# Pacing of the GpSimd scatters: a two-deep window for every batch and a short idle memset after each indirect DMA

A Trainium2 kernel in raw Bass, reviewed for correctness before it was run.

## The reference

~~~python
import numpy as np
import jax
import jax.numpy as jnp
def _softmax(x, axis=-1):
    return jax.nn.softmax(x, axis=axis)
def _gelu(x):
    return jax.nn.gelu(x, approximate=True)
def _silu(x):
    return jax.nn.silu(x)
def _sigmoid(x):
    return jax.nn.sigmoid(x)
def _layernorm(x, axis=-1, eps=1e-05):
    m = jnp.mean(x, axis=axis, keepdims=True)
    v = jnp.var(x, axis=axis, keepdims=True)
    return (x - m) / jnp.sqrt(v + eps)
def _scatter_add(tgt, idx, src, axis=0):
    return tgt.at[idx].add(src)
def _segment_sum(src, seg, n):
    return jax.ops.segment_sum(src, seg, n)
kernel_name = 'mk_sandwich_d1_jaxref_r8_afa092'
def setup_inputs(seed: int=0):
    np.random.seed(seed)
    _w = jnp.asarray
    def _L0_attn_setup():
        import jax, jax.numpy as jnp
        import numpy as np
        B, S, E, H = (4, 512, 128, 16)
        D = E // H
        def _phi(x):
            return jax.nn.elu(x) + 1.0
        key = jax.random.key(seed)
        k1, k2, k3 = jax.random.split(key, 3)
        x = jax.random.normal(k1, (B, S, E), dtype=jnp.float32)
        W_qkv = jax.random.normal(k2, (E, 3 * E), dtype=jnp.float32) * E ** (-0.5)
        b_qkv = jnp.zeros((3 * E,), dtype=jnp.float32)
        W_proj = jax.random.normal(k3, (E, E), dtype=jnp.float32) * E ** (-0.5)
        b_proj = jnp.zeros((E,), dtype=jnp.float32)
        return {'x': x, 'W_qkv': W_qkv, 'b_qkv': b_qkv, 'W_proj': W_proj, 'b_proj': b_proj}
    _L0_attn_in = _L0_attn_setup()
    def _L0_ffn_setup():
        import jax, jax.numpy as jnp
        import numpy as np
        EPS = 1e-05
        LN_EPS = 1e-05
        NUM_EXPERTS = 8
        TOP_K = 2
        HIDDEN = 128
        INTER = 256
        def _swiglu(x, wg, wu, wd):
            return jax.nn.silu(x @ wg) * (x @ wu) @ wd
        key = jax.random.key(seed)
        ks = jax.random.split(key, 10)
        B, S, H, I, E = (8, 512, HIDDEN, INTER, NUM_EXPERTS)
        std_h = 1.0 / np.sqrt(H)
        std_i = 1.0 / np.sqrt(I)
        return {'x': jax.random.normal(ks[0], (B, S, H), dtype=jnp.float32), 'ln_scale': jnp.ones((H,), dtype=jnp.float32), 'ln_bias': jnp.zeros((H,), dtype=jnp.float32), 'gate_w': jax.random.normal(ks[1], (E, H), dtype=jnp.float32) * 0.01, 'Wg': jax.random.normal(ks[2], (E, H, I), dtype=jnp.float32) * std_h, 'Wu': jax.random.normal(ks[3], (E, H, I), dtype=jnp.float32) * std_h, 'Wd': jax.random.normal(ks[4], (E, I, H), dtype=jnp.float32) * std_i, 'sWg': jax.random.normal(ks[5], (H, I), dtype=jnp.float32) * std_h, 'sWu': jax.random.normal(ks[6], (H, I), dtype=jnp.float32) * std_h, 'sWd': jax.random.normal(ks[7], (I, H), dtype=jnp.float32) * std_i}
    _L0_ffn_in = _L0_ffn_setup()
    _d = {'L0_attn_x': _L0_attn_in['x'], 'L0_attn_W_qkv': _L0_attn_in['W_qkv'], 'L0_attn_b_qkv': _L0_attn_in['b_qkv'], 'L0_attn_W_proj': _L0_attn_in['W_proj'], 'L0_attn_b_proj': _L0_attn_in['b_proj'], 'L0_ffn_ln_scale': _L0_ffn_in['ln_scale'], 'L0_ffn_ln_bias': _L0_ffn_in['ln_bias'], 'L0_ffn_gate_w': _L0_ffn_in['gate_w'], 'L0_ffn_Wg': _L0_ffn_in['Wg'], 'L0_ffn_Wu': _L0_ffn_in['Wu'], 'L0_ffn_Wd': _L0_ffn_in['Wd'], 'L0_ffn_sWg': _L0_ffn_in['sWg'], 'L0_ffn_sWu': _L0_ffn_in['sWu'], 'L0_ffn_sWd': _L0_ffn_in['sWd']}
    _x0 = _d['L0_attn_x']
    _d['L0_attn_x'] = jax.random.normal(jax.random.fold_in(jax.random.key(seed), 1), (8, 1024, 128), dtype=_x0.dtype)
    del _x0
    return _d
def reference(L0_attn_x, L0_attn_W_qkv, L0_attn_b_qkv, L0_attn_W_proj, L0_attn_b_proj, L0_ffn_ln_scale, L0_ffn_ln_bias, L0_ffn_gate_w, L0_ffn_Wg, L0_ffn_Wu, L0_ffn_Wd, L0_ffn_sWg, L0_ffn_sWu, L0_ffn_sWd):
    def _L0_attn_ref(x, W_qkv, b_qkv, W_proj, b_proj):
        import jax, jax.numpy as jnp
        import numpy as np
        B, S, E, H = (4, 512, 128, 16)
        D = E // H
        def _phi(x):
            return jax.nn.elu(x) + 1.0
        b, s, _ = x.shape
        qkv = (x @ W_qkv + b_qkv).reshape(b, s, 3, H, D)
        q, k, v = (qkv[:, :, 0], qkv[:, :, 1], qkv[:, :, 2])
        pq, pk = (_phi(q), _phi(k))
        kv = jnp.einsum('bshd,bshm->bhmd', pk, v)
        z = 1.0 / (jnp.einsum('bshd,bhd->bsh', pq, pk.sum(axis=1)) + 1e-06)
        attn = jnp.einsum('bshd,bhmd,bsh->bshm', pq, kv, z)
        attn = attn.reshape(b, s, H * D)
        _proj = attn @ W_proj + b_proj
        return attn
    def _L0_ffn_ref(x, ln_scale, ln_bias, gate_w, Wg, Wu, Wd, sWg, sWu, sWd):
        import jax, jax.numpy as jnp
        import numpy as np
        EPS = 1e-05
        LN_EPS = 1e-05
        NUM_EXPERTS = 8
        TOP_K = 2
        HIDDEN = 128
        INTER = 256
        def _swiglu(x, wg, wu, wd):
            return jax.nn.silu(x @ wg) * (x @ wu) @ wd
        B, S, H = x.shape
        xf = x.reshape(-1, H)
        mu = jnp.mean(xf, axis=-1, keepdims=True)
        var = jnp.var(xf, axis=-1, keepdims=True)
        xn = (xf - mu) * jax.lax.rsqrt(var + LN_EPS) * ln_scale + ln_bias
        logits = xn @ gate_w.T
        probs = jax.nn.softmax(logits, axis=-1)
        tk_probs, tk_idx = jax.lax.top_k(probs, TOP_K)
        tk_probs = tk_probs / (jnp.sum(tk_probs, axis=-1, keepdims=True) + EPS)
        onehot = tk_idx[..., None] == jnp.arange(NUM_EXPERTS)[None, None, :]
        w = jnp.sum(tk_probs[..., None] * onehot.astype(tk_probs.dtype), axis=1)
        out = _swiglu(xf, sWg, sWu, sWd)
        for e in range(NUM_EXPERTS):
            out = out + w[:, e:e + 1] * _swiglu(xf, Wg[e], Wu[e], Wd[e])
        return out.reshape(B, S, H)
    x = L0_attn_x
    x = x + _layernorm(_L0_attn_ref(_layernorm(x, axis=-1), L0_attn_W_qkv, L0_attn_b_qkv, L0_attn_W_proj, L0_attn_b_proj), axis=-1)
    x = x + _layernorm(_L0_ffn_ref(_layernorm(x, axis=-1), L0_ffn_ln_scale, L0_ffn_ln_bias, L0_ffn_gate_w, L0_ffn_Wg, L0_ffn_Wu, L0_ffn_Wd, L0_ffn_sWg, L0_ffn_sWu, L0_ffn_sWd), axis=-1)
    return x
_drawn_inputs = setup_inputs
def setup_inputs(seed=0):
    import zlib
    import numpy as np
    out = dict(_drawn_inputs(seed))
    spreads = {'L0_attn_b_qkv': (0.0, 0.1),
     'L0_attn_b_proj': (0.0, 0.1),
     'L0_ffn_ln_scale': (1.0, 0.2),
     'L0_ffn_ln_bias': (0.0, 0.1)}
    factors = {}
    for name, (base, spread) in spreads.items():
        noise = np.random.default_rng([zlib.crc32(name.encode()), seed]).standard_normal(out[name].shape)
        drawn = base * np.exp(spread * noise) if base else spread * noise
        out[name] = jnp.asarray(drawn.astype(out[name].dtype))
    for name, factor in factors.items():
        out[name] = (out[name] * factor).astype(out[name].dtype)
    return out
~~~

## The kernel before

This version passed the check below.

Parts that the change does not touch are left out, as marked.

~~~python
import concourse.bass as bass
from concourse import mybir
from contextlib import ExitStack
import itertools
import math
P = 128
E = 128
B, S = 8, 1024
NT = S // P
HEADS, D = 16, 8
INTER = 256
IC = INTER // P
NE = 8
TOK = B * S
W = 2 * P
CAP = TOK + W
ROW = E + 16
UNITS = 2 * TOK // W + NE
SLOTS = NE * CAP + NE * W
PADS = 2 * (NE * W + NE * W)
TILES = 2
WSLOTS = 4
XDEEP = 4
ROW_AT = 3
SLOTS_C = 4
LANES = 4
C_ADD_AT = (9, 14)
C_HELD_ADD_AT = (5, 11)
C_SCALE_ADD_AT = (3, 8)
C_GROUPS = ((0, 1, 8), (1, 2, 8), (3, 2, 8), (5, 2, 6), (7, 1, 4))
C_HELD = 3
QU = 8
GROUPS = UNITS // QU
HALF = QU // 2
HALVES = UNITS // HALF
YB = 4
STORED_FIRST = 2
FIRST = 5
WINDOW = 2
N1 = 32
LAST = 2 * TOK // W + NE - 1
N2 = UNITS - N1
J1 = N1 // QU
SEG = 3 * NE
FIRST_DONE = 48
SECOND_DONE = 64
LN_EPS = 1e-5
EPS = 1e-5
SHIFT = 17
WARM = 24
PHI_NEXT_AT = (20, 23)
PHI_1_AT = (5, 9, 13, 16, 20)
THIRD = 0.375
U_REST = 4
X_STATS_AT = (18, 19, 21, 23, 32, 33, 34, 35)
PHI_AT = (13, 16, 20, 22, 24, 26, 31)
WEIGHTS_AT = (3, 4, 5, 6, 7)
ROUTER_AT = tuple(range(47, 63))
PRODUCTS_AT = (44, 51, 62, 70)
SLOTS_AT = (63, 64, 65, 66)
RANK_AT = 4
FIRST_XNORM = 4
STAGES = 7
LATE = 2
STRAND = 6
SPLIT_STEP = 45
SEVENTH = B - 2
RANKS_OF = {5: SEVENTH, 21: B - 1}
T_AT = (14, 16)
LOGITS_AT = 18
COUNT_AT = 24
X_AHEAD = 3
SLOTS7_FROM = 5
MAIN_FROM = 5
ROUTER_FROM = 18
WEIGHTS_FROM = 21
SLOTS_FROM = 22
TABLE_FROM = 24
U_AFTER = 12
UT_AFTER = (14, 16)
EXP_AFTER = {4: SEVENTH, 20: B - 1}
SCATTER_AFTER = (4, 20)
MID = 8
PADS_AFTER = 26
TABLE2_BY = 27
ROWS_AT = 28
LATE_PRODUCTS_AT = (3, 6, 8, 11)
LATE_NORMS = 3
TABLE1_AT = tuple(range(1, 36, 2))
C_LOAD_AT = (51, 53, 55, 57, 59)
C_FROM = 53
C_STRAND = 3
C_NORM_FROM = {0: 62, 1: 67}
C_NORM_STEP = 2
PACK_AT = 5
XNT_AT = 6
Q_AT = 6
XN_TILES = {1: range(0, 4), 2: range(4, 6), 4: range(6, 8)}
EXP_AT = 5
KEEP = 2 * NT * E + NT
def program(nc, x, w_qkv, b_qkv, w_proj, b_proj, ln_scale, ln_bias, gate_w, wg, wu, wd, swg, swu, swd, out):
    f32, f32r, bf16, i32 = mybir.dt.float32, mybir.dt.float32r, mybir.dt.bfloat16, mybir.dt.int32
    ALU, ACT, AX = mybir.AluOpType, mybir.ActivationFunctionType, mybir.AxisListType
    ds = bass.ds
    x_v = x.rearrange("b (p t) f -> b p (t f)", t=NT)
    out_v = out.rearrange("b (p t) f -> b p (t f)", t=NT)
    wgu_dram = nc.dram_tensor("wgu_dram", (NE, P, 2 * INTER), f32, kind="Internal").ap()
    slots_dram = nc.dram_tensor("slots_dram", (SLOTS, ROW), f32, kind="Internal").ap()
    routed_dram = nc.dram_tensor("routed_dram", (2 * TOK + PADS, E), f32, kind="Internal").ap()
    routed_v = routed_dram[0:2 * TOK, :].rearrange("(b p t) f -> b p (t f)", b=B, p=P)
    ctx = ExitStack()
    with ctx:
        def sb(name, shape, dt=f32):
            return ctx.enter_context(nc.sbuf_tensor(name, shape, dt))
        def pb(name):
            return ctx.enter_context(nc.psum_tensor(name, [P, 512], f32))
        def sem(name):
            return ctx.enter_context(nc.semaphore(name))
        wqkv = sb("wqkv", [P, 3 * E])
        wgu = [sb("wgu_slots", [P, NE, 2 * INTER]), sb("pair_rows", [P, NE, 2 * INTER])]
        wdn = sb("wdn", [P, NE, IC * E])
        swgu = sb("swgu", [P, 2 * INTER])
        swdn = sb("swdn", [P, IC * E])
        ident = sb("ident", [P, P])
        ones = sb("ones", [P, P])
        ones_bf = sb("ones_bf", [P, 512], bf16)
        tri = sb("tri", [P, P], bf16)
        head_mask = sb("head_mask", [P, HEADS])
        bias3 = sb("bias3", [P, 3 * E])
        bias_bf = sb("bias_bf", [P, 3 * E], bf16)
        bias_part = sb("bias_part", [P, 3 * E], bf16)
        bias_acc = sb("bias_acc", [P, 3 * E])
        gate_t = sb("gate_t", [P, NE])
        gate_s = sb("gate_s", [P, NE])
        gate_c = sb("gate_c", [P, NE])
        gate_b = sb("gate_b", [P, NE])
        ln_sc = sb("ln_sc", [P, 1])
        ln_bi = sb("ln_bi", [P, 1])
        ln_bi_w = sb("ln_bi_w", [P, P])
        minus1 = sb("minus1", [P, 1])
        warm = sb("warm", [P, 1])
        rank_of = sb("rank_of", [P, NE])
        region = sb("region", [P, NE])
        tok2 = sb("tok2", [P, B * NT])
        powers = sb("powers", [P, QU])
        lower8 = sb("lower8", [P, NE, NE])
        unit_no = sb("unit_no", [P, UNITS])
        pad_rows = sb("pad_rows", [P, TILES * NE, ROW])
        keep = sb("keep", [P, B, KEEP])
        gu_stage = keep[:, B - 2:B, 0:NE // 2 * 2 * INTER]
        u_rows_ = sb("u_rows", [P, 2, NT, ROW])
        u_row = [u_rows_[:, i, :, :] for i in range(2)]
        slot_i = [sb(f"slot_i{i}", [P, 2 * NT], i32) for i in range(2)]
        spare_rows = keep[:, 4:6, :].rearrange("p b n -> p (b n)")[:, 0:TILES * NE * ROW].rearrange("p (e n) -> p e n", n=ROW)
        xn = sb("xn", [P, NT, ROW])
        xnT = sb("xnT", [P, S])
        q_e = sb("q_e", [P, 2, 512])
        k_e = sb("k_e", [P, 4, 2, E])
        pqT = sb("pqT", [P, S])
        pk = sb("pk", [P, NT, E])
        v1 = sb("v1", [P, NT, ROW])
        kvm = sb("kvm", [P, E + HEADS])
        att = sb("att", [P, NT, E])
        eps_z = sb("eps_z", [P, 2, HEADS], bf16)
        zr = sb("zr", [P, 2, 2, HEADS])
        nb_r = [sb(f"nb_r{i}", [P, 2 * NT]) for i in range(2)]
        uT = sb("uT", [P, S])
        st_a = sb("st_a", [P, NT, 6])
        st_r = [sb(f"st_r{i}", [P, 2 * NT, 6]) for i in range(2)]
        sum_a, gap_a, mean_a = (sb(f"{i}_a", [P, NT]) for i in ("sum", "gap", "mean"))
        sum_r, gap_r, mean_r, var_r = (sb(f"{i}_r", [P, 2 * NT]) for i in ("sum", "gap", "mean", "var"))
        ve_a, nt_a, r_a = (sb(f"{i}_a", [P, NT]) for i in ("ve", "nt", "r"))
        ve_r, nt_r = sb("ve_r", [P, 3 * NT]), sb("nt_r", [P, 3 * NT])
        r_r = [sb(f"r_r{i}", [P, 3 * NT]) for i in range(2)]
        r_4 = sb("r_4", [P, NT])
        ve = sb("ve", [P, 2 * NT])
        nt_ = sb("nt_", [P, 2 * NT])
        lg = sb("lg", [P, NT, NE])
        lg2 = sb("lg2", [P, NT, NE])
        cand = sb("cand", [P, NT, NE])
        oh1 = sb("oh1", [P, NT, NE])
        oh2 = sb("oh2", [P, NT, NE])
        oh_bf = sb("oh_bf", [P, NT, NE], bf16)
        total = sb("total", [P, NE])
        total_new = sb("total_new", [P, NE])
        total_bf = sb("total_bf", [P, NE], bf16)
        m1 = sb("m1", [P, NT])
        m2 = sb("m2", [P, NT])
        i2 = sb("i2", [P, NT])
        r_in = sb("r_in", [P, NT, NE + 1])
        r_exp = sb("r_exp", [P, NT, NE + 1])
        esum = sb("esum", [P, NT])
        den = sb("den", [P, NT])
        pos = sb("pos", [P, NT, NE])
        slot_f = sb("slot_f", [P, 2 * NT])
        act_s = sb("act_s", [P, 2, 512])
        hid_s = sb("hid_s", [P, 2, 2, 512])
        act_g = [act_s[:, 0, :], act_s[:, 1, :], q_e[:, 0, :], q_e[:, 1, :]]
        hid = hid_s[:, :, :, :].rearrange("p a c n -> p (a c) n")
        xb = [xn, v1]
        yb = [pk, pqT[:, :].rearrange("p (t n) -> p t n", n=E),
              wgu[0][:, WSLOTS:WSLOTS + 2, :].rearrange("p e n -> p (e n)").rearrange("p (t n) -> p t n", n=E), att]
        xbT = sb("xbT", [P, XDEEP, W])
        yi = sb("yi", [P, 2 * YB, NT], i32)
        other = sb("other", [P, 2 * YB, NT])
        yw = sb("yw", [P, 2 * YB, NT])
        cnt = sb("cnt", [P, NE])
        cnt2 = sb("cnt2", [P, NE])
        tl_i = sb("tl_i", [P, 2 * NE], i32)
        tl_s = sb("tl_s", [P, 2 * NE], i32)
        tl = sb("tl", [P, 2 * NE])
        tl_2 = sb("tl_2", [P, 2 * NE])
        tl8 = sb("tl8", [P, NE, NE])
        cum = sb("cum", [P, NE])
        gain = sb("gain", [P, NE])
        through = sb("through", [P, 1 + NE])
        expert_key = sb("expert_key", [P, NE])
        lower = sb("lower", [P, SEG, SEG])
        length = sb("length", [P, SEG])
        terms = sb("terms", [P, SEG, SEG])
        ends = sb("ends", [P, 1 + SEG])
        starts = sb("starts", [P, 1 + SEG])
        key = sb("key", [P, 1 + SEG])
        gain_seg = sb("gain_seg", [P, SEG])
        first_row = sb("first_row", [P, N2])
        past = sb("past", [P, N2 * SEG])
        pk_sum = sb("pk_sum", [P, UNITS])
        pk_i = sb("pk_i", [P, UNITS], i32)
        unit_row = sb("unit_row", [P, UNITS], i32)
        unit_e = sb("unit_e", [P, 2 + UNITS])
        unit_ei = sb("unit_ei", [P, UNITS], i32)
        own_terms = sb("own_terms", [P, GROUPS, QU])
        own_f = sb("own_f", [P, GROUPS])
        own_i = sb("own_i", [P, GROUPS], i32)
        before_i = sb("before_i", [P, GROUPS], i32)
        unit_pack = sb("unit_pack", [P, GROUPS], i32)
        unit_ef = sb("unit_ef", [P, UNITS])
        unit_w = sb("unit_w", [P, UNITS], i32)
        unit_word = sb("unit_word", [P, UNITS], i32)
        pad_f = sb("pad_f", [P, NE])
        pad_i = sb("pad_i", [P, NE], i32)
        shift = sb("shift", [P, 2, 2 * NT])
        st_c = sb("st_c", [P, 2 * NT, 6])
        r_c = sb("r_c", [P, 2, 2 * NT])
        bank_t = [pb("bank_t0"), pb("bank_t1")]
        bank_p = [pb("bank_p0"), pb("bank_p1")]
        bank_g = [pb("bank_g0"), pb("bank_g1")]
        bank_h = [pb("bank_h0"), pb("bank_h1")]
        ring = [bank_g[0], bank_h[0], bank_g[1], bank_h[1]]
        w_loaded, sw_loaded, ew_loaded = sem("w_loaded"), sem("sw_loaded"), sem("ew_loaded")
        x_loaded = [sem("x_loaded0"), sem("x_loaded1")]
        consts = sem("consts")
        spares = sem("spares")
        w_out = sem("w_out")
        w_in = [sem(f"w_in{i}") for i in range(WSLOTS)]
        spare_in = sem("spare_in")
        setup = sem("setup")
        setup_ps = sem("setup_ps")
        zero_rows, bias_set, xn_dve = sem("zero_rows"), sem("bias_set"), sem("xn_dve")
        attn_ps, xnT_ps, q_ps, kv_ps, sum_ps = sem("attn_ps"), sem("xnT_ps"), sem("q_ps"), sem("kv_ps"), sem("sum_ps")
        uT_ps, logit_ps, rank_ps = sem("uT_ps"), sem("logit_ps"), sem("rank_ps")
        gate_ps, up_ps, y_ps, xbT_ps = sem("gate_ps"), sem("up_ps"), sem("y_ps"), sem("xbT_ps")
        cnt_ps = sem("cnt_ps")
        sgate_ps, sup_ps, sy_ps = sem("sgate_ps"), sem("sup_ps"), sem("sy_ps")
        xnT_sb, q_exp, kv_exp, uT_sb, r_done = sem("xnT_sb"), sem("q_exp"), sem("kv_exp"), sem("uT_sb"), sem("r_done")
        xbT_sb = sem("xbT_sb")
        ssilu, sy_sb = sem("ssilu"), sem("sy_sb")
        silu, y_sb = sem("silu"), sem("y_sb")
        y_normed = sem("y_normed")
        norm_done = sem("norm_done")
        u_dve, u_act, xn_act = sem("u_dve"), sem("u_act"), sem("xn_act")
        logit_read, rank_read = sem("logit_read"), sem("rank_read")
        dve = sem("dve")
        sp_passed = sem("sp_passed")
        dve_passed, pool_passed = sem("dve_passed"), sem("pool_passed")
        att_sb, pq_sb, pk_sb, kvm_sb = sem("att_sb"), sem("pq_sb"), sem("pk_sb"), sem("kvm_sb")
        x1_done = sem("x1_done")
        r_ready, oh_ready, slots_ready, rc_ready = sem("r_ready"), sem("oh_ready"), sem("slots_ready"), sem("rc_ready")
        hid_sb, yi_sb = sem("hid_sb"), sem("yi_sb")
        shid_sb = sem("shid_sb")
        pads_ready, table_ready = sem("pads_ready"), sem("table_ready")
        res_ready = sem("res_ready")
        lane_out = [sem("lane_out0"), sem("lane_out1"), sem("lane_out2"), sem("lane_out3")]
        pads_in = sem("pads_in")
        xb_in = [sem(f"xb_in{i}") for i in range(QU)]
# ... lines 286 to 325 left out
        def _(sp):
# ... lines 327 to 372 left out
                i = n % QU
                sp.dma_start(xb[i // HALF][:, TILES * (i % HALF):TILES * (i % HALF) + TILES, :],
                             rows_of_units[ds(at, 1), :, :, :].rearrange("n p t f -> (n p) t f")).then_inc(xb_in[i], 16)
            def first_weights(n):
                load_weights(n, sp.value_load(unit_ei[0:1, n:n + 1], min_val=0, max_val=NE - 1))
            def first_rows(n):
                at = sp.value_load(unit_row[0:1, n:n + 1], min_val=0, max_val=(SLOTS // W - 1) << ROW_AT)
                load_unit(n, (at >> ROW_AT).with_bounds(min_val=0, max_val=SLOTS // W - 1))
            def load_pads():
                sp.wait_ge(pads_ready, 1)
                for e in range(NE):
                    row = sp.value_load(pad_i[0:1, e:e + 1], min_val=0, max_val=NE * CAP - W)
                    sp.dma_start(slots_dram[ds(row, W), :].rearrange("(p t) n -> p (t n)", t=TILES),
                                 pad_rows[:, TILES * e:TILES * e + TILES, :].rearrange("p t n -> p (t n)")).then_inc(pads_in, 16)
            def load_pair(b):
                if b >= SLOTS_C:
                    sp.wait_ge(pair_read, b - SLOTS_C + 1)
                sp.dma_start(pair(b).rearrange("p t c n -> p (t c n)"), routed_v[b, :, :]).then_inc(pair_in[b % SLOTS_C], 16)
            def load_last_pair():
                sp.wait_ge(pair_read, B - SLOTS_C)
                for done, at in ((pair_in[(B - 1) % SLOTS_C], slice(0, NT * E)), (pair_in_2, slice(NT * E, 2 * NT * E))):
                    sp.dma_start(pair(B - 1).rearrange("p t c n -> p (t c n)")[:, at], routed_v[B - 1, :, at]).then_inc(done, 16)
            def store(b):
                sp.wait_ge(res_ready, b + 1)
                sp.dma_start(out_v[b, :, :], kept(b, 0, NT * E)).then_inc(stored, 16)
            def store_last():
                mid = NT // 2 * E
                for i, (a, z) in enumerate(((mid, 2 * mid), (0, mid))):
                    sp.wait_ge(res_ready, B + i)
                    sp.dma_start(out_v[B - 1, :, a:z], kept(B - 1, a, z)).then_inc(stored, 16)
            sp.wait_ge(table_ready, 1)
            sp.wait_ge(w_out, 32)
            for n in range(WSLOTS):
                first_weights(n)
            for lane in lane_out:
                sp.wait_ge(lane, 16 * (2 * NT // LANES) * FIRST)
            sp.wait_ge(xnT_ps, 2 * B)
            for n in range(HALF):
                first_rows(n)
            sp.wait_ge(sum_ps, B)
            for n in range(HALF, QU):
                first_rows(n)
            for n in range(LAST - WSLOTS):
                sp.wait_ge(up_ps, n + 1)
                if n + WSLOTS == N1:
                    sp.wait_ge(table_ready, 2)
                number = load_word(n)
                load_weights(n + WSLOTS, (number & (NE - 1)).with_bounds(min_val=0, max_val=NE - 1))
                if n == PADS_AFTER:
                    load_pads()
                if n % HALF == 0:
                    sp.wait_ge(yi_sb, n // HALF + 1)
                if n + QU < N1 or N1 <= n < LAST - QU:
                    load_unit(n + QU, (number >> ROW_AT).with_bounds(min_val=0, max_val=SLOTS // W - 1))
                if n == ROWS_AT:
                    sp.wait_ge(pads_in, 16 * NE)
                    for lane in lane_out:
                        sp.wait_ge(lane, 16 * (2 * NT // LANES) * B)
                if n in (ROWS_AT, ROWS_AT + 1):
                    half = N1 + (n - ROWS_AT) * HALF
                    for i in range(half, half + HALF):
                        first_rows(i)
                if n == C_LOAD_AT[0]:
                    for place in y_out:
                        for done in place:
                            sp.wait_ge(done, 16 * HALF * (FIRST_DONE // HALF // YB))
                if n in C_LOAD_AT:
                    load_pair(C_LOAD_AT.index(n))
            for place in y_out:
                for done in place:
                    sp.wait_ge(done, 16 * HALF * (SECOND_DONE // HALF // YB))
            for b in range(FIRST, B - 1):
                load_pair(b)
            for b in range(STORED_FIRST):
                store(b)
            for place in range(YB):
                for done in y_out[place]:
                    sp.wait_ge(done, 16 * len([n for n in range(LAST) if n // HALF % YB == place]))
            load_last_pair()
            for b in range(STORED_FIRST, B - 1):
                store(b)
            store_last()
            sp.wait_ge(stored, 16 * (B + 1))
        @block.gpsimd
        def _(pool):
            g = nc.gpsimd
            n = [0]
            def link(ins):
                n[0] += 1
                ins.then_inc(setup, 1)
            link(g.memset(ident[:, :], 0.0))
            link(g.memset(ones[:, :], 1.0))
            link(g.memset(ones_bf[:, :], 1.0))
            link(g.memset(tri[:, :], 1.0))
            link(g.memset(head_mask[:, :], 1.0))
            link(g.memset(lower8[:, :, :], 1.0))
            link(g.memset(lower[:, :, :], 1.0))
            link(g.memset(through[:, 0:1], 0.0))
            link(g.memset(ends[:, 0:1], 0.0))
            link(g.memset(starts[:, SEG:SEG + 1], float(NE * ((1 << SHIFT) + CAP))))
            for i in range(2):
                link(g.memset(u_row[i][:, :, E + 4:ROW], 0.0))
            link(g.memset(v1[:, :, E:E + 1], 1.0))
            link(g.memset(total[:, :], 0.0))
            link(g.memset(total_bf[:, :], 0.0))
            link(g.iota(rank_of[:, :], [[-1, NE]], base=NE, channel_multiplier=0, allow_small_or_imprecise_dtypes=True))
            for e in range(NE):
                link(g.memset(region[:, e:e + 1], float(e * CAP)))
            for e in range(NE):
                link(g.memset(expert_key[:, e:e + 1], float(e * ((1 << SHIFT) + CAP))))
            link(g.iota(first_row[:, :], [[W, N2]], base=0, channel_multiplier=0, allow_small_or_imprecise_dtypes=True))
            for i in range(QU):
                link(g.memset(powers[:, i:i + 1], float(NE ** i)))
            link(g.memset(unit_e[:, 0:2], 0.0))
            link(g.iota(tok2[:, :].rearrange("p (b t) -> p b t", b=B), [[2 * S, B], [2, NT]], base=0, channel_multiplier=2 * NT, allow_small_or_imprecise_dtypes=True))
            link(g.iota(unit_no[:, :], [[1, UNITS]], base=0, channel_multiplier=0, allow_small_or_imprecise_dtypes=True))
            pool.wait_ge(setup, n[0])
            link(g.affine_select(out=ident[:, :], in_=ident[:, :], compare_op=ALU.not_equal, fill=1.0, base=0, pattern=[[-1, P]], channel_multiplier=1))
            link(g.affine_select(out=tri[:, :], in_=tri[:, :], compare_op=ALU.is_gt, fill=0.0, base=0, pattern=[[1, P]], channel_multiplier=-1))
            link(g.affine_select(out=lower8[:, :, :], in_=lower8[:, :, :], compare_op=ALU.is_ge, fill=0.0, base=0, pattern=[[1, NE], [-1, NE]], channel_multiplier=0))
            link(g.affine_select(out=lower[:, :, :], in_=lower[:, :, :], compare_op=ALU.is_ge, fill=0.0, base=0, pattern=[[1, SEG], [-1, SEG]], channel_multiplier=0))
            link(g.affine_select(out=head_mask[:, :], in_=head_mask[:, :], compare_op=ALU.is_ge, fill=0.0, base=0, pattern=[[-D, HEADS]], channel_multiplier=1))
            pool.wait_ge(setup, n[0])
            g.affine_select(out=head_mask[:, :], in_=head_mask[:, :], compare_op=ALU.is_ge, fill=0.0, base=D - 1, pattern=[[D, HEADS]], channel_multiplier=-1).then_inc(consts, 1)
            pool.wait_ge(zero_rows, 2)
            link(g.iota(spare_rows[:, :, E:E + 1], [[2, TILES * NE], [0, 1]], base=2 * TOK + 2 * NE * W, channel_multiplier=2 * TILES * NE, allow_small_or_imprecise_dtypes=True))
            link(g.iota(pad_rows[:, :, E:E + 1], [[2 * P, TILES * NE], [0, 1]], base=2 * TOK, channel_multiplier=2, allow_small_or_imprecise_dtypes=True))
            pool.wait_ge(setup, n[0])
            pool.sem_inc(spares, 1)
            pool.wait_ge(ew_loaded, 16 * (4 + NE))
            def scatter(k, par):
                pool.wait_ge(slots_ready, k + 1)
                for i in range(2 * NT):
                    t, c = divmod(i, 2)
                    at = k * 2 * NT + i
                    if (i % LANES if k < FIRST else i) == 0 and at:
                        for lane in lane_out:
                            pool.wait_ge(lane, 16 * (at // LANES))
                    if k >= FIRST and i >= WINDOW:
                        pool.wait_ge(lane_out[(at - WINDOW) % LANES], 16 * ((at - WINDOW) // LANES + 1))
                    g.indirect_dma_start(slots_dram, bass.IndirectOffsetOnAxis(ap=slot_i[par][:, c * NT + t:c * NT + t + 1], axis=0),
                                         u_row[par][:, t, :], None).then_inc(lane_out[i % LANES], 16)
            def scatter_y(n):
                h, k = n // HALF, n % HALF
                if k == 0:
                    pool.wait_ge(yi_sb, h + 1)
                for t in range(TILES):
                    pool.wait_ge(y_sb, TILES * n + t + 1)
                    at = TILES * k + t
                    g.indirect_dma_start(routed_dram, bass.IndirectOffsetOnAxis(ap=yi[:, h % (2 * YB), at:at + 1], axis=0), yb[h % YB][:, at, :], None).then_inc(y_out[h % YB][t], 16)
            for k in range(SEVENTH):
                scatter(k, k % 2)
            for n in range(SCATTER_AFTER[0]):
                scatter_y(n)
            scatter(SEVENTH, SEVENTH % 2)
            for n in range(*SCATTER_AFTER):
                scatter_y(n)
            scatter(B - 1, (B - 1) % 2)
            for n in range(SCATTER_AFTER[1], LAST):
                scatter_y(n)
        @block.tensor
        def _(pe):
            mm = nc.tensor.matmul
            pe.wait_ge(consts, 1)
            def gate_sums():
                pe.wait_ge(setup_ps, 1)
                mm(bank_h[0][:, 0:NE], ones[:, :], gate_s[:, :], start=True, stop=True)
                mm(bank_h[0][:, NE:2 * NE], ln_bi_w[:, :], gate_t[:, :], start=True, stop=True).then_inc(setup_ps, 1)
            def attn(k):
                pe.wait_ge(kvm_sb, k + 1)
                pe.wait_ge(pq_sb, 2 * k + 2)
                pe.wait_ge(pk_sb, 4 * k + 4)
                for i in range(4):
                    bank = attn_bank(k, i)
                    if k == 0 and i == 3:
                        pe.wait_ge(setup_ps, 3)
                    if i == 3 and has(k - 2):
                        pe.wait_ge(sy_sb, 2 * (k - 1))
                    for h in range(2):
                        t = 2 * i + h
                        mm(bank[:, 256 * h:256 * h + E + HEADS], pqT[:, t * P:(t + 1) * P], kvm[:, :], start=h == 0, stop=False)
                    sums = bank[:, :].rearrange("p (h n) -> p h n", h=2)[:, :, E:E + HEADS]
                    mm(sums, ones_bf[:, 0:P], eps_z[:, :, :], start=False, stop=True).then_inc(attn_ps, 1)
            def transpose_xn(f):
                pe.wait_ge(xn_act, of(f, 1, 1))
                for i in range(2):
                    if f == 0 and i == 1:
                        pe.wait_ge(xn_dve, 1)
                    if has(f - 2):
                        if i == 0:
                            pe.wait_ge(uT_sb, of(f, 2, -2))
                        else:
                            pe.wait_ge(rank_read, f - 1)
                    elif has(f - 1):
                        if i == 0:
                            pe.wait_ge(kvm_sb, f)
                        else:
                            pe.wait_ge(xnT_sb, 2 * f)
                    for t in range(4 * i, 4 * i + 4):
                        last = nc.tensor.transpose(bank_t[i][:, (t % 4) * P:(t % 4 + 1) * P], xn[:, t, 0:E], ident[:, :])
                    last.then_inc(xnT_ps, 1)
            def queries(f):
                for i in range(2):
                    pe.wait_ge(xnT_sb, of(f, 2, i + 1))
                    if not is_int(f) or f > 0:
                        pe.wait_ge(att_sb, of(f, 4, i - 1))
                    if f == 0:
                        mm(bank_p[i][:, :], wqkv[:, 0:E], xnT[:, i * 512:(i + 1) * 512], start=True, stop=False)
                        pe.wait_ge(bias_set, 1)
                        mm(bank_p[i][:, :], bias_bf[:, 0:E], ones_bf[:, :], start=False, stop=True).then_inc(q_ps, 1)
                    else:
                        mm(bank_p[i][:, :], bias_bf[:, 0:E], ones_bf[:, :], start=True, stop=False)
                        mm(bank_p[i][:, :], wqkv[:, 0:E], xnT[:, i * 512:(i + 1) * 512], start=False, stop=True).then_inc(q_ps, 1)
            def keys_values(f):
                if f == 1:
                    pe.wait_ge(setup_ps, 3)
                if has(f - 2):
                    pe.wait_ge(shid_sb, 4 * (f - 1))
                for i in range(4):
                    if i == 3:
                        pe.wait_ge(pq_sb, 2 * f + 1)
                    for h in range(2):
                        t = 2 * i + h
                        o = kv_bank(f, i)[:, 256 * h:256 * h + 256]
                        mm(o, ones_bf[:, 0:P], bias_bf[:, E:3 * E], start=True, stop=False)
                        last = mm(o, xnT[:, t * P:(t + 1) * P], wqkv[:, E:3 * E], start=False, stop=True)
                    last.then_inc(kv_ps, 1)
            def key_sums(f):
                for t in range(NT):
                    if t % 2 == 0:
                        pe.wait_ge(pk_sb, of(f, 4, t // 2 + 1))
                    last = mm(bank_t[0][:, 0:E + 1], pk[:, t, :], v1[:, t, 0:E + 1], start=t == 0, stop=t == NT - 1)
                last.then_inc(sum_ps, 1)
            def shared(m, par, stage, tiles=range(4)):
                half = 1 if stage in (3, 5, 6) else 0
                H = m * 2 + half
                k = par * 2 + half
                first = is_int(m) and m == 0 and half == 0
                def gate_up(c, which):
                    bank = ring[(k + 2 * c + which) % 4]
                    last = mm(bank[:, :], swgu[:, which * INTER + c * P:which * INTER + (c + 1) * P], uT_at(m)[:, half * 512:(half + 1) * 512], start=True, stop=True)
                    last.then_inc(sup_ps if which else sgate_ps, 1)
                if first and stage == 0:
                    pe.wait_ge(setup_ps, 3)
                if stage in (0, 3):
                    pe.wait_ge(uT_sb, of(m, 2, half + 1))
                    if half:
                        pe.wait_ge(shid_sb, of(m, 4, 1))
                    gate_up(0, 0)
                if stage in (1, 3):
                    if half:
                        pe.wait_ge(ssilu, of(m, 4, 2))
                    gate_up(0, 1)
                if stage in (2, 5):
                    if stage == 2 and not late(m):
                        pe.wait_ge(att_sb, of(m, 4, 7))
                    gate_up(1, 0)
                    if stage == 2 and not late(m):
                        pe.wait_ge(att_sb, of(m, 4, 8))
                    if not first:
                        pe.wait_ge(sy_sb, of(m, 2, half))
                    gate_up(1, 1)
                if stage in (4, 6):
                    pe.wait_ge(shid_sb, of(m, 4, 2 * half + 2))
                    for t in tiles:
                        for c in range(IC):
                            last = mm(ring[k % 4][:, t * P:(t + 1) * P], hid_s[:, half, c, t * P:(t + 1) * P], swdn[:, c * E:(c + 1) * E], start=c == 0, stop=c == IC - 1)
                    if t == 3:
                        last.then_inc(sy_ps, 1)
            def transpose_u(k, par, uses):
                for i in uses:
                    pe.wait_ge(u_act if i else u_dve, of(k, 1, 1))
                    if i == 1 and has(k + 1):
                        pe.wait_ge(kvm_sb, of(k, 1, 2))
                    if i == 1 and k == B - 1:
                        pe.wait_ge(uT_sb, 2 * k + 1)
                    for t in range(4 * i, 4 * i + 4):
                        last = nc.tensor.transpose(u_bank(k, i)[:, (t % 4) * P:(t % 4 + 1) * P], u_row[par][:, t, 0:E], ident[:, :])
                    last.then_inc(uT_ps, 1)
            def logits(k):
                for t in range(NT):
# ... lines 654 to 657 left out
            def ranks(m):
                pe.wait_ge(oh_ready, of(m, 1, 1))
                o = bank_t[1]
                if m in (FIRST, B - 1):
                    mm(o[:, 128:128 + NE], ones_bf[:, 0:P], total_bf[:, :], start=True, stop=True)
                oh = oh_bf[:, :, :].rearrange("p t e -> p (t e)")
# ... lines 664 to 801 left out
        def _(act):
            A = nc.scalar.activation
# ... lines 804 to 958 left out
        def _(dv):
# ... lines 960 to 1016 left out
            link(v.memset(bias_bf[:, :], 0.0))
            rest = 1e-6 / 32
            for p in range(0, P, 32):
                mantissa, power = math.frexp(rest)
                part = math.ldexp(round(mantissa * 256) / 256, power)
                inc(v.memset(eps_z[p:p + 32, :, :], part))
                rest -= part
            wait()
            def weights_setup():
# ... lines 1026 to 1108 left out
            def norms(k, g, par):
# ... lines 1110 to 1121 left out
                if k is not None and (not is_int(k) or k >= 2):
                    for lane in lane_out:
                        dv.wait_ge(lane, 16 * (2 * NT // LANES) * (k - 1))
                    dv.sem_inc(dve_passed, 1)
                v.scalar_tensor_tensor(out=nb_r[par][:, a:z], in0=mean_r[:, a:z], scalar=-0.5, in1=r_r[par][:, NT + a:NT + z], op0=ALU.mult, op1=ALU.mult).then_inc(norm_done, 1)
# ... lines 1127 to 1216 left out
            def slots(m, par):
                dv.wait_ge(rank_ps, of(m, 1, 1))
                wait(total_at[0])
                if m == FIRST:
                    v.tensor_copy(cnt[:, :], bank_t[1][:, 128:128 + NE]).then_inc(count1, 1)
                if m == B - 1:
# ... lines 1223 to 1386 left out
            def step(s, par):
                phis = phi_1 if s == 1 else phi(s) if has(s) else nothing()
                side = [(phis, PHI_1_AT if s == 1 else PHI_AT),
# ... lines 1390 to 1393 left out
                        (products(s - 1, 1 - par) if has(s - 1) and not late(s - 1) else nothing(), PRODUCTS_AT),
                        (table1() if s == FIRST + 2 else nothing(), TABLE1_AT)]
                if is_int(s) and s == 0:
                    for _ in side[0][0]:
# ... lines 1398 to 1577 left out
            assert not pieces
            rest = last_stage()
            held = False
            for n_ in range(N1, LAST):
                unit(n_)
                for _ in range(C_STRAND):
                    if n_ >= C_FROM and not held:
                        held = next(rest)
            for _ in rest:
                pass
_INS = ['L0_attn_x', 'L0_attn_W_qkv', 'L0_attn_b_qkv', 'L0_attn_W_proj', 'L0_attn_b_proj', 'L0_ffn_ln_scale',
        'L0_ffn_ln_bias', 'L0_ffn_gate_w', 'L0_ffn_Wg', 'L0_ffn_Wu', 'L0_ffn_Wd', 'L0_ffn_sWg', 'L0_ffn_sWu', 'L0_ffn_sWd']
def kernel(**inputs):
    import numpy as _np
    import concourse.bacc as _bacc
    from concourse import mybir as _mybir
    from concourse.bass_utils import run_bass_kernel_spmd as _run
    nc = _bacc.Bacc("TRN2", target_bir_lowering=False, num_devices=1)
    arrays, args = {}, []
    for name in _INS:
        a = _np.ascontiguousarray(inputs[name])
        arrays[f"in_{name}"] = a
        args.append(nc.dram_tensor(f"in_{name}", a.shape, _mybir.dt.from_np(a.dtype), kind="ExternalInput").ap())
    args.append(nc.dram_tensor("out_dram", (B, S, E), _mybir.dt.float32, kind="ExternalOutput").ap())
# ... lines 1602 to 1605 left out
~~~

## The change

The change spaces out the indirect DMAs that GpSimd issues. Every batch's slot scatter now uses the two-deep window that only batches from `FIRST` on used before, in place of groups of four. After each scatter in `scatter` and `scatter_y`, GpSimd also clears a small scratch tile `idle` of 160 bytes per partition, which acts as a fixed pause before the next descriptor generation. The data moved and the semaphore totals stay the same.

~~~diff
--- before.py
+++ after.py
@@ -23,8 +23,9 @@
 XDEEP = 4
 ROW_AT = 3
 SLOTS_C = 4
 LANES = 4
+REST = 160
 C_ADD_AT = (9, 14)
 C_HELD_ADD_AT = (5, 11)
 C_SCALE_ADD_AT = (3, 8)
 C_GROUPS = ((0, 1, 8), (1, 2, 8), (3, 2, 8), (5, 2, 6), (7, 1, 4))
@@ -151,8 +152,9 @@
         u_rows_ = sb("u_rows", [P, 2, NT, ROW])
         u_row = [u_rows_[:, i, :, :] for i in range(2)]
         slot_i = [sb(f"slot_i{i}", [P, 2 * NT], i32) for i in range(2)]
         spare_rows = keep[:, 4:6, :].rearrange("p b n -> p (b n)")[:, 0:TILES * NE * ROW].rearrange("p (e n) -> p e n", n=ROW)
+        idle = sb("idle", [P, REST], mybir.dt.uint8)
         xn = sb("xn", [P, NT, ROW])
         xnT = sb("xnT", [P, S])
         q_e = sb("q_e", [P, 2, 512])
         k_e = sb("k_e", [P, 4, 2, E])
@@ -499,28 +501,32 @@
             link(g.iota(pad_rows[:, :, E:E + 1], [[2 * P, TILES * NE], [0, 1]], base=2 * TOK, channel_multiplier=2, allow_small_or_imprecise_dtypes=True))
             pool.wait_ge(setup, n[0])
             pool.sem_inc(spares, 1)
             pool.wait_ge(ew_loaded, 16 * (4 + NE))
+            def rest():
+                g.memset(idle[:, :], 0)
             def scatter(k, par):
                 pool.wait_ge(slots_ready, k + 1)
                 for i in range(2 * NT):
                     t, c = divmod(i, 2)
                     at = k * 2 * NT + i
-                    if (i % LANES if k < FIRST else i) == 0 and at:
+                    if i == 0 and at:
                         for lane in lane_out:
                             pool.wait_ge(lane, 16 * (at // LANES))
-                    if k >= FIRST and i >= WINDOW:
+                    if i >= WINDOW:
                         pool.wait_ge(lane_out[(at - WINDOW) % LANES], 16 * ((at - WINDOW) // LANES + 1))
                     g.indirect_dma_start(slots_dram, bass.IndirectOffsetOnAxis(ap=slot_i[par][:, c * NT + t:c * NT + t + 1], axis=0),
                                          u_row[par][:, t, :], None).then_inc(lane_out[i % LANES], 16)
+                    rest()
             def scatter_y(n):
                 h, k = n // HALF, n % HALF
                 if k == 0:
                     pool.wait_ge(yi_sb, h + 1)
                 for t in range(TILES):
                     pool.wait_ge(y_sb, TILES * n + t + 1)
                     at = TILES * k + t
                     g.indirect_dma_start(routed_dram, bass.IndirectOffsetOnAxis(ap=yi[:, h % (2 * YB), at:at + 1], axis=0), yb[h % YB][:, at, :], None).then_inc(y_out[h % YB][t], 16)
+                    rest()
             for k in range(SEVENTH):
                 scatter(k, k % 2)
             for n in range(SCATTER_AFTER[0]):
                 scatter_y(n)
~~~

## The check

The check is the build for the chip, then a run in the instruction-level simulator with its race detector on. The run must end, and the outputs must be finite and agree with the reference within bounds. The ways it can end:

A. it passes
B. a data race: two accesses to the same memory (SBUF, PSUM or DRAM) that nothing orders, a PSUM bank conflict among them
C. a semaphore race: a wait that different increments can meet, or an increment or clear that is not ordered with a wait and can change what the wait sees
D. deadlock or hang: instructions wait on each other for ever, whether the build finds the cycle, the simulator stops, or the run times out
E. NaN or inf turns up in an output or on the way
F. wrong values: finite, but they differ from the reference by more than the check allows
G. a read of memory that was never written or still holds another tile's data, or an access out of bounds
H. the build refuses the kernel: no space, an operand or instruction that the hardware rules do not allow, or a check of the builder such as low-precision accumulation
I. the chip stops the program with an error

## The review, before the run

**Lane semaphores in `scatter`.** Each batch issues 16 DMAs, with `at = 16k + i` on lane `i % 4`.
- At `i == 0` Pool waits on every lane for `16 * (at // LANES)` = 64k, so all earlier batches have landed.
- `i == 1` has no wait, but its previous user of lane 1 was covered by that full wait.
- `i == 2` waits on lane 0 for `16 * (4k + 1)`, and `i == 3` waits on lane 1 for the same value.
- `i == 4` reuses lane 0, whose DMA was waited for at `i == 2`.
- In general, DMA `at - 4` was waited for when `at - 2` was issued, so no lane ever has two DMAs in flight. That is the condition the Trainium skill's DMA page sets for reading a completion count without ambiguity.

**Other waiters on the lanes.**
- DVE waits for `16 * (2 * NT // LANES) * (k - 1)` before it overwrites `u_row[par]`. That is 64(k-1), exactly the end of scatter k-2.
- SP waits for 64·`FIRST` = 320 and later 64·8 = 512.
- Each lane still gets four increments of 16 per batch, so these totals hold. On each lane the increments arrive in order, so a later DMA cannot supply a missing count.
- The old code already ran this window for batches 5 to 7, beside the same kind of DVE wait. Extending it to batches 0 to 4 adds no new pattern.

**Deadlock.** Pool's order of `scatter` and `scatter_y` calls is unchanged. Every new wait names a DMA that Pool itself issued earlier. The memset has no wait. Nothing new depends on another engine, so no cycle appears. The cost is about 270 extra small Pool instructions and less overlap.

**`scatter_y`.** Its waits on `yi_sb` and `y_sb` and its increments of `y_out[h % YB][t]` are untouched. `rest()` comes after the issue and touches neither `yi` nor `yb`.

**The `idle` tile.** It is written only by Pool and never read, so there is no stale or uninitialised read. Two consecutive memsets write the same bytes with no semaphore between them, and this is the place that deserves the least trust. Their only order is Pool's own program order.
- The Trainium skill's GPSIMD page warns about a Pool instruction reading partitions that a different core wrote. Here there is no read.
- Core k writes its own partitions 16k to 16k+15 in both memsets, in order, with the same zero.
- A detector that demanded a completed wait for same-engine write after write would object. One that respects in-order writes would not. The visible code has no earlier non-PE example that settles this.

**SBUF space.**
- The visible `sb` tiles sum to 212,264 bytes per partition, or 212,640 with each rounded up to 32 bytes.
- Adding 160 gives 212,800.
- The Trainium skill's SBUF page leaves about 208 KiB after the descriptor scratch. That leaves less than 200 bytes.
- It fits, though narrowly. An unseen allocation in the omitted lines, or the builder's own constants, could use the rest. The uint8 dtype keeps the cost to 160 bytes.

**Alignment.** 160 is a multiple of 32, so the tensors allocated after `idle` keep their element alignment.

**Operand rules.** This is a memset of an SBUF uint8 tile on 128 partitions with value 0. There is no PSUM operand and no arithmetic on narrow data.

**Names.** `rest` is local to the Pool function. DVE's variable of the same name lives in another function. `idle` is in the enclosing scope before the block runs.

**Numerics.** The scatter sources, offsets and destinations are unchanged. Only pacing differs, so the values should match the passing version.

Chances: A 76%, B 11%, C 3%, D 2%, E 0.5%, F 1%, G 0.5%, H 5.5%, I 0.5%.

Forecast: A

## The result

The version failed with a data race.

~~~text
RaceCondition: Single-core race (core 0)
WRITE(idle) without proper synchronization with prior op WRITE(idle) which is Pool instruction #59, but this WRITE is only synchronized with Pool instructions through #57.
Prior Instruction I-1795 :  PL Memset out=[dt.uint8@idle_set:[[160, 128], [1, 160]]] mode=Const constant=0 
Current Instruction I-1799 :  PL Memset out=[dt.uint8@idle_set:[[160, 128], [1, 160]]] mode=Const constant=0 
~~~

## The repair

A later version passed the same check. Against the failing version:

~~~diff
--- before.py
+++ after.py
@@ -18,19 +18,19 @@
 UNITS = 2 * TOK // W + NE
 SLOTS = NE * CAP + NE * W
 PADS = 2 * (NE * W + NE * W)
 TILES = 2
 WSLOTS = 4
 XDEEP = 4
 ROW_AT = 3
 SLOTS_C = 4
 LANES = 4
-REST = 160
+REST = 128
 C_ADD_AT = (9, 14)
 C_HELD_ADD_AT = (5, 11)
 C_SCALE_ADD_AT = (3, 8)
 C_GROUPS = ((0, 1, 8), (1, 2, 8), (3, 2, 8), (5, 2, 6), (7, 1, 4))
 C_HELD = 3
 QU = 8
 GROUPS = UNITS // QU
 HALF = QU // 2
 HALVES = UNITS // HALF
@@ -276,18 +276,19 @@
         sp_passed = sem("sp_passed")
         dve_passed, pool_passed = sem("dve_passed"), sem("pool_passed")
         att_sb, pq_sb, pk_sb, kvm_sb = sem("att_sb"), sem("pq_sb"), sem("pk_sb"), sem("kvm_sb")
         x1_done = sem("x1_done")
         r_ready, oh_ready, slots_ready, rc_ready = sem("r_ready"), sem("oh_ready"), sem("slots_ready"), sem("rc_ready")
         hid_sb, yi_sb = sem("hid_sb"), sem("yi_sb")
         shid_sb = sem("shid_sb")
         pads_ready, table_ready = sem("pads_ready"), sem("table_ready")
         res_ready = sem("res_ready")
+        rested = sem("rested")
         lane_out = [sem("lane_out0"), sem("lane_out1"), sem("lane_out2"), sem("lane_out3")]
         pads_in = sem("pads_in")
         xb_in = [sem(f"xb_in{i}") for i in range(QU)]
         y_out = [[sem(f"y_out{i}_{t}") for t in range(TILES)] for i in range(YB)]
         stored = sem("stored")
         minus_set = sem("minus_set")
         pair_in = [sem(f"pair_in{i}") for i in range(SLOTS_C)]
         pair_in_2 = sem("pair_in_2")
         pair_sum, pair_read = sem("pair_sum"), sem("pair_read")
@@ -496,20 +497,23 @@
             link(g.affine_select(out=head_mask[:, :], in_=head_mask[:, :], compare_op=ALU.is_ge, fill=0.0, base=0, pattern=[[-D, HEADS]], channel_multiplier=1))
             pool.wait_ge(setup, n[0])
             g.affine_select(out=head_mask[:, :], in_=head_mask[:, :], compare_op=ALU.is_ge, fill=0.0, base=D - 1, pattern=[[D, HEADS]], channel_multiplier=-1).then_inc(consts, 1)
             pool.wait_ge(zero_rows, 2)
             link(g.iota(spare_rows[:, :, E:E + 1], [[2, TILES * NE], [0, 1]], base=2 * TOK + 2 * NE * W, channel_multiplier=2 * TILES * NE, allow_small_or_imprecise_dtypes=True))
             link(g.iota(pad_rows[:, :, E:E + 1], [[2 * P, TILES * NE], [0, 1]], base=2 * TOK, channel_multiplier=2, allow_small_or_imprecise_dtypes=True))
             pool.wait_ge(setup, n[0])
             pool.sem_inc(spares, 1)
             pool.wait_ge(ew_loaded, 16 * (4 + NE))
+            rests = [0]
             def rest():
-                g.memset(idle[:, :], 0)
+                g.memset(idle[:, :], 0).then_inc(rested, 1)
+                rests[0] += 1
+                pool.wait_ge(rested, rests[0])
             def scatter(k, par):
                 pool.wait_ge(slots_ready, k + 1)
                 for i in range(2 * NT):
                     t, c = divmod(i, 2)
                     at = k * 2 * NT + i
                     if i == 0 and at:
                         for lane in lane_out:
                             pool.wait_ge(lane, 16 * (at // LANES))
                     if i >= WINDOW:
~~~

## Which parts matter

Each of these was run through the same check:

- only the part of the repair at lines 27 to 27 (from `REST = 160`) of the failing version: failed with a data race, as before
- only the part of the repair at lines 285 to 285 (from `lane_out = [sem("lane_out0"), sem("lane_out1"), sem("lane_out2"), sem(`) of the failing version: failed with a data race, as before
- the repair without its part at lines 27 to 27 (from `REST = 160`) of the failing version: passed the check
- the repair without its part at lines 505 to 506 (from `def rest():`) of the failing version: failed with a data race, as before

## Why

**The fault.** The change adds a helper that Pool calls after every scatter DMA:

`g.memset(idle[:, :], 0)`

Every call writes all 160 bytes of the one tile `idle` on all 128 partitions. The memset increments no semaphore, so no wait names its completion. Each call after the first is therefore a second write of the same bytes with no synchronisation against the previous one. The checker did not accept program order on Pool in place of a wait here. Its message sets WRITE(idle) against a prior WRITE(idle), both Pool memsets of `[[160, 128], [1, 160]]`.

**Why the other waits do not help.** In `scatter`, trips `i = 0` and `i = 1` of batch 0 issue two memsets with no wait between them, because `if i >= WINDOW` is false for both. From `i = 2` on there is a wait, but it is on `lane_out`, which only DMAs increment. It covers the DMA numbered `at - 2`, which was issued before both of the two latest memsets. At `i == 0` of a later batch the four lane waits cover the DMA numbered `at - 1`, which again was issued before the latest memset. In `scatter_y` the waits on `yi_sb` and `y_sb` name no memset of `idle` either. No existing wait can certify the preceding memset.

**The numbers in the message.** The prior write is Pool instruction #59 and synchronisation reaches #57. The printed Pool code has 52 `memset`, `iota` and `affine_select` instructions before the first scatter. The last two are iotas waited for by `pool.wait_ge(setup, n[0])`. If five instructions outside that count come first, #57 is the second of those iotas and #59 the first memset of `idle`. The pair would then be trips 0 and 1 of batch 0. This fits, but the offset of five and the tool's way of numbering are not shown, so the exact trip is not settled.

**The repair.** It gives the memset an increment and makes Pool wait for it:

- `g.memset(idle[:, :], 0).then_inc(rested, 1)`
- `pool.wait_ge(rested, rests[0])`

`rests[0]` is the number of memsets issued so far, so the wait passes only once every one of them has finished. The next memset then starts after a completed predecessor. The calls number 8 · 16 = 128 in `scatter` and 71 · 2 = 142 in `scatter_y`, and each adds exactly one increment and one wait on the same engine. This is a real order, not a silencing of the check.

**Which parts matter.** The repair without its part in `rest()` failed with the same race. The declaration `rested = sem("rested")` alone also failed; it is only the name that the other lines need. `REST = 128` alone failed, and the repair without it passed. The width of the memset therefore has nothing to do with the fault, and SBUF space was not the problem. The declaration and the body of `rest()` together are enough.

The window change in `scatter` stays in the passing version, so it is not the cause. Whether a separate scratch tile for each call, or a wait only at some calls, would also pass was not run.

## On a chip

Probably only the checker objects: both memsets write the same zeros and no printed line reads `idle`. The Trainium skill's GPSIMD page says that each core serves its own 16 partitions and moves to the next instruction after its own share, so each byte would be written by the same core both times. This rests on that page and the code; nothing was run on a chip.

## The review in hindsight

The review found the right place. It said of the two memsets that "Their only order is Pool's own program order" and that a detector demanding a completed wait would object. It then gave B 11% and forecast A.

The step that went wrong is the low weight given after "The visible code has no earlier non-PE example that settles this." That sentence holds for a pure second write, but the same Pool function holds strong evidence. `tri` and `ident` are filled by `g.memset` and then rewritten in place by `g.affine_select`, with `pool.wait_ge(setup, n[0])` between. `head_mask` is rewritten twice in place, with another such wait between the two `affine_select` calls. These are accesses by one engine to the same tile and partitions, and the code that passes the check orders each with a semaphore. They include reads, so they do not strictly prove the rule for a pure second write. They do show that the printed Pool setup does not lean on Pool's program order for a rewritten tile, while `rest()` carries no `then_inc`.

"Here there is no read" and "the same zero" bear on harm on the chip; the detector refused the pair all the same. The lane arithmetic, the deadlock argument, the space argument and the values were right.

## What to carry to other kernels

When raw semaphore code gains a repeated instruction on one scratch tile, ask which completion orders each write after the one before. In the run above the race detector refused a write after a write on one engine although both wrote the same constant. A wait on DMAs issued before an instruction says nothing about that instruction. A dummy or delay instruction that rewrites one tile is checked like any other write: here giving it its own increment and a wait made the check pass, and the tile's size (160 or 128 bytes) made no difference.
